# Expert FFN routing phase: zero-filling the tail rows of the expert output buffer in DRAM beside the existing zero-fill of the dispatch buffer

A Trainium2 kernel in raw Bass, reviewed for correctness before it was run.

## The reference

~~~python
import numpy as np
import jax
import jax.numpy as jnp
def _softmax(x, axis=-1):
    return jax.nn.softmax(x, axis=axis)
def _gelu(x):
    return jax.nn.gelu(x, approximate=True)
def _silu(x):
    return jax.nn.silu(x)
def _sigmoid(x):
    return jax.nn.sigmoid(x)
def _layernorm(x, axis=-1, eps=1e-05):
    m = jnp.mean(x, axis=axis, keepdims=True)
    v = jnp.var(x, axis=axis, keepdims=True)
    return (x - m) / jnp.sqrt(v + eps)
def _scatter_add(tgt, idx, src, axis=0):
    return tgt.at[idx].add(src)
def _segment_sum(src, seg, n):
    return jax.ops.segment_sum(src, seg, n)
kernel_name = 'mk_gps_d1_gnn_r32_ebbc3b'
def setup_inputs(seed: int=0):
    np.random.seed(seed)
    _w = jnp.asarray
    def _rec_inputs():
        import jax
        import jax.numpy as jnp
        _gk = jax.random.key(seed)
        x = -8.776e-05 + 1 * jax.random.normal(jax.random.fold_in(_gk, 1), (3125, 256), jnp.float32)
        src = jax.random.randint(jax.random.fold_in(_gk, 2), (50000,), 0, 3125, jnp.int32)
        dst = jnp.minimum((3125 * jax.random.uniform(jax.random.fold_in(_gk, 3), (50000,)) ** 2.0).astype(jnp.int32), 99999)
        _o = jnp.argsort(dst, stable=True)
        src = src[_o]
        dst = dst[_o]
        return (x, src, dst)
    x, src, dst = _rec_inputs()
    def _L0_gnn_setup():
        import jax, jax.numpy as jnp
        import numpy as np
        N_NODES = 625
        N_EDGES = 10000
        D = 256
        N_LAYERS = 3
        BN_EPS = 1e-05
        key = jax.random.key(seed)
        ks = jax.random.split(key, 5)
        x = jax.random.normal(ks[0], (N_NODES, D), dtype=jnp.float32)
        src = jax.random.randint(ks[1], (N_EDGES,), 0, N_NODES)
        dst = jax.random.randint(ks[2], (N_EDGES,), 0, N_NODES)
        scale = 1.0 / np.sqrt(D)
        thetas = jax.random.normal(ks[3], (N_LAYERS, D, D), dtype=jnp.float32) * scale
        phis = jax.random.normal(ks[4], (N_LAYERS, D, D), dtype=jnp.float32) * scale
        gammas = jnp.ones((N_LAYERS, D), dtype=jnp.float32)
        betas = jnp.zeros((N_LAYERS, D), dtype=jnp.float32)
        return {'x': x, 'src': src, 'dst': dst, 'thetas': thetas, 'phis': phis, 'gammas': gammas, 'betas': betas}
    _L0_gnn_all = _L0_gnn_setup()
    _L0_gnn_in = {k: v for k, v in _L0_gnn_all.items() if k in ('thetas', 'phis', 'gammas', 'betas')}
    del _L0_gnn_all
    def _L0_mix_setup():
        import jax, jax.numpy as jnp
        import numpy as np
        D_MODEL = 256
        NUM_HEADS = 8
        DEPTH = D_MODEL // NUM_HEADS
        B, L = (32, 128)
        def _feature_map(x):
            return jax.nn.elu(x) + 1.0
        key = jax.random.key(seed)
        ks = jax.random.split(key, 9)
        sc = 1.0 / np.sqrt(D_MODEL)
        return {'x': jax.random.normal(ks[0], (B, L, D_MODEL), dtype=jnp.float32), 'wq': jax.random.normal(ks[1], (D_MODEL, D_MODEL), dtype=jnp.float32) * sc, 'bq': jnp.zeros((D_MODEL,), dtype=jnp.float32), 'wk': jax.random.normal(ks[2], (D_MODEL, D_MODEL), dtype=jnp.float32) * sc, 'bk': jnp.zeros((D_MODEL,), dtype=jnp.float32), 'wv': jax.random.normal(ks[3], (D_MODEL, D_MODEL), dtype=jnp.float32) * sc, 'bv': jnp.zeros((D_MODEL,), dtype=jnp.float32), 'wo': jax.random.normal(ks[4], (D_MODEL, D_MODEL), dtype=jnp.float32) * sc, 'bo': jnp.zeros((D_MODEL,), dtype=jnp.float32)}
    _L0_mix_all = _L0_mix_setup()
    _L0_mix_in = {k: v for k, v in _L0_mix_all.items() if k in ('wq', 'bq', 'wk', 'bk', 'wv', 'bv', 'wo', 'bo')}
    del _L0_mix_all
    def _L0_ffn_setup():
        import jax, jax.numpy as jnp
        import numpy as np
        E = 8
        K = 2
        D = 256
        H = 512
        DOUT = 256
        EPS = 1e-05
        key = jax.random.key(seed)
        ks = jax.random.split(key, 9)
        s = 0.02
        return {'x': jax.random.normal(ks[0], (4, 256, D), jnp.float32), 'gamma': 1.0 + 0.05 * jax.random.normal(ks[1], (D,), jnp.float32), 'beta': 0.05 * jax.random.normal(ks[2], (D,), jnp.float32), 'Wr': 0.01 * jax.random.normal(ks[3], (D, E), jnp.float32), 'br': jnp.zeros((E,), jnp.float32), 'W1': s * jax.random.normal(ks[4], (E, D, H), jnp.float32), 'b1': s * jax.random.normal(ks[5], (E, H), jnp.float32), 'W2': s * jax.random.normal(ks[6], (E, H, DOUT), jnp.float32), 'b2': s * jax.random.normal(ks[7], (E, DOUT), jnp.float32)}
    _L0_ffn_all = _L0_ffn_setup()
    _L0_ffn_in = {k: v for k, v in _L0_ffn_all.items() if k in ('gamma', 'beta', 'Wr', 'br', 'W1', 'b1', 'W2', 'b2')}
    del _L0_ffn_all
    return {'x': x, 'src': src, 'dst': dst, 'L0_gnn_thetas': _L0_gnn_in['thetas'], 'L0_gnn_phis': _L0_gnn_in['phis'], 'L0_gnn_gammas': _L0_gnn_in['gammas'], 'L0_gnn_betas': _L0_gnn_in['betas'], 'L0_mix_wq': _L0_mix_in['wq'], 'L0_mix_bq': _L0_mix_in['bq'], 'L0_mix_wk': _L0_mix_in['wk'], 'L0_mix_bk': _L0_mix_in['bk'], 'L0_mix_wv': _L0_mix_in['wv'], 'L0_mix_bv': _L0_mix_in['bv'], 'L0_mix_wo': _L0_mix_in['wo'], 'L0_mix_bo': _L0_mix_in['bo'], 'L0_ffn_gamma': _L0_ffn_in['gamma'], 'L0_ffn_beta': _L0_ffn_in['beta'], 'L0_ffn_Wr': _L0_ffn_in['Wr'], 'L0_ffn_br': _L0_ffn_in['br'], 'L0_ffn_W1': _L0_ffn_in['W1'], 'L0_ffn_b1': _L0_ffn_in['b1'], 'L0_ffn_W2': _L0_ffn_in['W2'], 'L0_ffn_b2': _L0_ffn_in['b2']}
def reference(x, src, dst, L0_gnn_thetas, L0_gnn_phis, L0_gnn_gammas, L0_gnn_betas, L0_mix_wq, L0_mix_bq, L0_mix_wk, L0_mix_bk, L0_mix_wv, L0_mix_bv, L0_mix_wo, L0_mix_bo, L0_ffn_gamma, L0_ffn_beta, L0_ffn_Wr, L0_ffn_br, L0_ffn_W1, L0_ffn_b1, L0_ffn_W2, L0_ffn_b2):
    import jax
    import jax.numpy as jnp
    def _L0_gnn_ref(x, src, dst, thetas, phis, gammas, betas):
        import jax, jax.numpy as jnp
        import numpy as np
        N_NODES = 625
        N_EDGES = 10000
        D = 256
        N_LAYERS = 3
        BN_EPS = 1e-05
        N = x.shape[0]
        for l in range(thetas.shape[0]):
            xi = x[src]
            xj = x[dst]
            e = jax.nn.relu((xj - xi) @ thetas[l].T + xi @ phis[l].T)
            agg = jax.ops.segment_max(e, src, num_segments=N)
            agg = jnp.where(agg < -1e+30, 0.0, agg)
            mu = agg.mean(axis=0)
            var = agg.var(axis=0)
            x = jax.nn.relu((agg - mu) * jax.lax.rsqrt(var + BN_EPS) * gammas[l] + betas[l])
        return x
    def _L0_mix_ref(x, wq, bq, wk, bk, wv, bv, wo, bo):
        import jax, jax.numpy as jnp
        import numpy as np
        D_MODEL = 256
        NUM_HEADS = 8
        DEPTH = D_MODEL // NUM_HEADS
        B, L = (32, 128)
        def _feature_map(x):
            return jax.nn.elu(x) + 1.0
        b, l, _ = x.shape
        q = (x @ wq + bq).reshape(b, l, NUM_HEADS, DEPTH)
        k = (x @ wk + bk).reshape(b, l, NUM_HEADS, DEPTH)
        v = (x @ wv + bv).reshape(b, l, NUM_HEADS, DEPTH)
        q = _feature_map(q)
        k = _feature_map(k)
        kv = jnp.einsum('blhd,blhe->bhde', k, v)
        k_sum = jnp.sum(k, axis=1)
        qkv = jnp.einsum('blhd,bhde->blhe', q, kv)
        normalizer = jnp.einsum('blhd,bhd->blh', q, k_sum) + 1e-06
        out = qkv / normalizer[..., None]
        out = out.reshape(b, l, D_MODEL)
        return out @ wo + bo
    def _L0_ffn_ref(x, gamma, beta, Wr, br, W1, b1, W2, b2):
        import jax, jax.numpy as jnp
        import numpy as np
        E = 8
        K = 2
        D = 256
        H = 512
        DOUT = 256
        EPS = 1e-05
        mu = jnp.mean(x, axis=-1, keepdims=True)
        var = jnp.mean(jnp.square(x - mu), axis=-1, keepdims=True)
        xn = (x - mu) * jax.lax.rsqrt(var + EPS) * gamma + beta
        logits = jnp.einsum('bsd,de->bse', xn, Wr) + br
        top_vals, top_idx = jax.lax.top_k(logits, K)
        w = jax.nn.softmax(top_vals, axis=-1)
        w_full = jnp.einsum('bsk,bske->bse', w, jax.nn.one_hot(top_idx, E, dtype=w.dtype))
        y = jnp.zeros(x.shape[:-1] + (DOUT,), x.dtype)
        for e in range(E):
            h = jax.nn.gelu(jnp.einsum('bsd,dh->bsh', xn, W1[e]) + b1[e], approximate=False)
            y_e = jnp.einsum('bsh,hd->bsd', h, W2[e]) + b2[e]
            y = y + y_e * w_full[..., e, None]
        return y
    xn = _layernorm(x, axis=-1)
    x = x + _L0_gnn_ref(xn, src, dst, L0_gnn_thetas, L0_gnn_phis, L0_gnn_gammas, L0_gnn_betas) + _L0_mix_ref(xn[None], L0_mix_wq, L0_mix_bq, L0_mix_wk, L0_mix_bk, L0_mix_wv, L0_mix_bv, L0_mix_wo, L0_mix_bo)[0]
    x = x + _L0_ffn_ref(_layernorm(x, axis=-1)[None], L0_ffn_gamma, L0_ffn_beta, L0_ffn_Wr, L0_ffn_br, L0_ffn_W1, L0_ffn_b1, L0_ffn_W2, L0_ffn_b2)[0]
    return x
_drawn_inputs = setup_inputs
def setup_inputs(seed=0):
    import zlib
    import numpy as np
    out = dict(_drawn_inputs(seed))
    spreads = {'L0_gnn_gammas': (1.0, 0.2),
     'L0_gnn_betas': (0.0, 0.1),
     'L0_mix_bq': (0.0, 2.0),
     'L0_mix_bk': (0.0, 2.0),
     'L0_mix_bv': (0.0, 0.1),
     'L0_mix_bo': (0.0, 0.1),
     'L0_ffn_br': (0.0, 0.1)}
    factors = {'L0_mix_wq': 8.0,
     'L0_mix_wk': 7.467,
     'L0_mix_wv': 3.628,
     'L0_ffn_gamma': 7.822,
     'L0_ffn_beta': 6.592,
     'L0_ffn_b1': 8.0,
     'L0_ffn_b2': 5.477}
    for name, (base, spread) in spreads.items():
        noise = np.random.default_rng([zlib.crc32(name.encode()), seed]).standard_normal(out[name].shape)
        drawn = base * np.exp(spread * noise) if base else spread * noise
        out[name] = jnp.asarray(drawn.astype(out[name].dtype))
    for name, factor in factors.items():
        out[name] = (out[name] * factor).astype(out[name].dtype)
    return out
~~~

## The kernel before

This version passed the check below.

Parts that the change does not touch are left out, as marked.

~~~python
from contextlib import ExitStack
import numpy as np
import concourse.bass as bass
from concourse import mybir
F32 = mybir.dt.float32
F16 = mybir.dt.float16
I32 = mybir.dt.int32
U32 = mybir.dt.uint32
ALU = mybir.AluOpType
ACT = mybir.ActivationFunctionType
AX_X = mybir.AxisListType.X
RMAX = bass.bass_isa.ReduceOp.max
P = 128
N = 3125
D = 256
H2 = D // P
NT = -(-N // P)
NP = NT * P
LAST = N - (NT - 1) * P
NE = 50000
EB = 125
NB = NE // EB
CB = 20
NC = NB // CB
LAYERS = 3
MID = NP // 2
ROWS = NP + 1
K = 8
WIN = 56 * K
NW = -(-(NE + NE // P + 2 * NT) // WIN)
NEG = -3.0e38
DEGCAP = 4095
HEADS = 8
DH = D // HEADS
EXPERTS = 8
HID = 512
EPS = 1e-5
U = 5
def build(nc, t, out, gnn_only=False):
    ctx = ExitStack()
    with ctx:
        def sb(name, shape, dt=F32):
            return ctx.enter_context(nc.sbuf_tensor(name, shape, dt))
        phase_sems = []
        def sem(name):
            phase_sems.append(nc.alloc_semaphore(name=name))
            return phase_sems[-1]
        gather_sems = {}
        def gsem(name):
            if name not in gather_sems:
                gather_sems[name] = nc.alloc_semaphore(name=name)
            return gather_sems[name]
        def end_phase():
# ... lines 54 to 58 left out
            for s in phase_sems:
                nc.release_semaphore(s)
            phase_sems.clear()
        ps = [ctx.enter_context(nc.psum_tensor(f"bank{i}", [P, 512], F32)) for i in range(8)]
        def dram(name, shape, dt=F32):
            return nc.dram_tensor(name, shape, dt).ap()
# ... lines 65 to 70 left out
        held = ctx.enter_context(nc.semaphore("held"))
# ... lines 72 to 85 left out
        def sb2(name, shape, dt=F32):
            return c2.enter_context(nc.sbuf_tensor(name, shape, dt))
# ... lines 88 to 92 left out
        with ExitStack() as c1:
            def sb1(name, shape, dt=F32):
                return c1.enter_context(nc.sbuf_tensor(name, shape, dt))
# ... lines 96 to 143 left out
            with nc.Block() as block:
# ... lines 145 to 219 left out
                def _(dve):
# ... lines 221 to 241 left out
                    dve.wait_ge(made, n_consts)
                    step(dve.tensor_tensor(oh_hi[:], iota[0:EB, 0:NT].unsqueeze(1).broadcast_to([EB, NB, NT]),
                                           hi_e[:].unsqueeze(2).broadcast_to([EB, NB, NT]), ALU.is_equal))
                    with dve.Fori(0, NC // 2) as j:
                        for i in range(2):
                            dve.wait_ge(hist_used, 2 * j + i + 1)
                            dve.tensor_tensor(
                                oh_lo[i][:], iota[0:EB, 0:P].unsqueeze(1).broadcast_to([EB, CB, P]),
                                lo_e[:, bass.ds((2 * j + i) * CB, CB)].unsqueeze(2).broadcast_to([EB, CB, P]),
                                ALU.is_equal).then_inc(oh_ready, 1)
                    dve.wait_ge(degree_ready, 1)
# ... lines 253 to 258 left out
                    step(dve.tensor_copy(idv[:], idf[:]))
                    step(dve.tensor_copy(xin[:, :, D:D + 1].bitcast(I32), idv[:].unsqueeze(2)))
                    dve.wait_ge(key_loaded, 16)
                    for h in range(NT):
# ... lines 263 to 270 left out
                    shape = [P, NT, NT]
                    step(dve.tensor_tensor(sel3[:], iota[:, 0:NT].unsqueeze(2).broadcast_to(shape),
                                           tq_f[:, 0, :].unsqueeze(1).broadcast_to(shape), ALU.is_equal))
                    step(dve.tensor_tensor(sel3[:], sel3[:], deg[:].unsqueeze(1).broadcast_to(shape), ALU.mult))
                    step(dve.tensor_reduce(tmax[:], sel3[:], AX_X, ALU.max))
                    dve.sem_inc(tmax_ready, 1)
                    dve.wait_ge(tmax_done, 1)
                    step(dve.memset(slotbase[:, 0:1], 0.0))
                    step(dve.tensor_tensor_scan(slotbase[:, 1:NT + 1], tmax_all[:], zeros25[:], 0.0, ALU.add, ALU.add))
                    step(dve.tensor_tensor(sel3[:], iota[:, 0:NT].unsqueeze(1).broadcast_to(shape),
                                           tq_f[:, 0, :].unsqueeze(2).broadcast_to(shape), ALU.is_equal))
                    step(dve.tensor_tensor(sel3[:], sel3[:], slotbase[:, 0:NT].unsqueeze(1).broadcast_to(shape), ALU.mult))
                    step(dve.tensor_reduce(nbase[:], sel3[:], AX_X, ALU.add))
                    spw = WIN // K
# ... lines 285 to 296 left out
        with ExitStack() as c3:
            def sb3(name, shape, dt=F32):
                return c3.enter_context(nc.sbuf_tensor(name, shape, dt))
# ... lines 300 to 308 left out
            RG = 5
# ... lines 310 to 329 left out
            with nc.Block() as block:
# ... lines 331 to 394 left out
                def _(dve):
# ... lines 396 to 408 left out
                    for h in range(NT):
                        dve.tensor_tensor_scan(xpre[:, 1:NB, h], hist[:, 0:NB - 1, h],
                                               zscan[:].broadcast_to([P, NB - 1]), nbase[:, h:h + 1],
                                               ALU.add, ALU.add)
                    dve.wait_ge(made2, 3)
# ... lines 414 to 416 left out
                    QD = CB // 4
                    NSTEP = 6
                    with dve.Fori(0, windows) as w:
                        with dve.Fori(0, NC // 2) as j:
                            for i in range(2):
# ... lines 422 to 431 left out
                                for qd in range(QD):
                                    dve.wait_ge(eq_ready, cc * QD + qd + 1)
                                    dve.tensor_tensor(eqm[qd % 2][:], ps[qd % 2][0:EB, 0:4 * EB]
                                                      .rearrange("p (a b) -> p a b", a=4),
                                                      earlier[:].unsqueeze(1).broadcast_to([EB, 4, EB]),
                                                      ALU.mult).then_inc(eq_masked, 1)
                                dve.wait_ge(r_ready, cc + 1)
                                for hb in range(2):
                                    c0 = bass.ds((2 * j + i) * CB + hb * (CB // 2), CB // 2)
                                    ins = dve.tensor_tensor(
                                        rm[hb][:], ps[2 + 2 * i + hb][0:EB, 0:CB * NT]
                                        .rearrange("p (a c b) -> p a c b", c=2, b=NT),
                                        oh_hi[:, c0, :].unsqueeze(2).broadcast_to([EB, CB // 2, 2, NT]), ALU.mult)
                                ins.then_inc(r_read, 1)
                                dve.wait_ge(r_read, cc + 2)
# ... lines 447 to 458 left out
                        dve.tensor_scalar(tab_i[:], ps[7][:, 0:WIN], float(MID), None, ALU.add).then_inc(win_read, 1)
                        dve.tensor_tensor(tcmp[:], slotbase[0:WIN // 4, 1:NT].unsqueeze(1).broadcast_to([WIN // 4, 4, NT - 1]),
                                          gnum[:].unsqueeze(2).broadcast_to([WIN // 4, 4, NT - 1]),
                                          ALU.is_le).then_inc(table_chain, 1)
                        dve.wait_ge(table_chain, w * 2 + 1)
# ... lines 464 to 473 left out
        def sb4(name, shape, dt=F32):
            return c4.enter_context(nc.sbuf_tensor(name, shape, dt))
# ... lines 476 to 531 left out
        with ExitStack() as c5:
            def sb5(name, shape, dt=F32):
                return c5.enter_context(nc.sbuf_tensor(name, shape, dt))
            QC = 400
            NQ = NP // QC
# ... lines 537 to 555 left out
            with ExitStack() as c6:
                def sb6(name, shape, dt=F32):
                    return c6.enter_context(nc.sbuf_tensor(name, shape, dt))
# ... lines 559 to 676 left out
            kb = [c7.enter_context(nc.sbuf_tensor(f"kb{k}", [P, 2 * D], F32)) for k in range(U)]
            ke = [c7.enter_context(nc.sbuf_tensor(f"ke{k}", [P, D], F32)) for k in range(U)]
            vf = [c7.enter_context(nc.sbuf_tensor(f"vf{k}", [P, H2, P + 1], F32)) for k in range(U)]
# ... lines 680 to 759 left out
            qe = [c8.enter_context(nc.sbuf_tensor(f"qe{k}", [P, QC], F32)) for k in range(2)]
# ... lines 761 to 842 left out
        HK = K // 2
# ... lines 844 to 897 left out
            bstats = sb4(f"bstats_{l}", [P, H2, 7, 6])
            bmv = sb4(f"bmv_{l}", [P, H2, 2])
            scale = sb4(f"scale_{l}", [P, H2])
            shift = sb4(f"shift_{l}", [P, H2])
            rows = ProjectRows(l + 1) if l + 1 < LAYERS else None
            if rows is None:
                y_ready, y_turned, y_added = sem("y_ready"), sem("y_turned"), sem("y_added")
                out_ready = sem("out_ready")
            with nc.Block() as block:
                @block.tensor
                def _(pe):
                    def body(i, k, again):
                        pe.wait_ge(sum_ready, i * U + k + 1)
                        if again:
                            pe.wait_ge(agg_copied, (i - 1) * U + k + 1)
                        for h in range(H2):
                            mm = pe.transpose(ps[k][:, h * P:(h + 1) * P], st[k][:, h * P:(h + 1) * P], ident[:])
                        mm.then_inc(sum_turned, 1)
                    tile_loop(pe, body)
                    pe.wait_ge(agg_copied, NT)
                    if rows:
                        rows.tensor(pe)
                    else:
                        def body(i, k, again):
                            pe.wait_ge(out_ready, i * U + k + 1)
                            if again:
                                pe.wait_ge(y_added, (i - 1) * U + k + 1)
                            for h in range(H2):
                                mm = pe.transpose(ps[k][:, h * P:(h + 1) * P], xs[k][:, h, :], ident[:])
                            mm.then_inc(y_turned, 1)
                        tile_loop(pe, body)
                @block.scalar
                def _(act):
                    def body(i, k, again):
                        act.wait_ge(sum_turned, i * U + k + 1)
                        act.activation(agg_t[:, :, bass.ds((i * U + k) * P, P)],
                                       ps[k][:, 0:D].rearrange("p (h q) -> p h q", h=H2), ACT.Relu
                                       ).then_inc(agg_copied, 1)
                    tile_loop(act, body)
                    act.wait_ge(bvar_ready, 1)
                    act.activation(scale[:], scale[:], ACT.Sqrt).then_inc(bstd_ready, 1)
                    act.wait_ge(bn_ready, 1)
                    def body(i, k, again):
                        if again:
                            act.wait_ge(rows.ab_ready if rows else y_turned, (i - 1) * U + k + 1)
                        for h in range(H2):
                            ins = act.activation(xs[k][:, h, :], agg_t[:, h, bass.ds((i * U + k) * P, P)], ACT.Relu,
                                                 bias=shift[:, h:h + 1], scale=scale[:, h:h + 1])
                        ins.then_inc(rows.in_ready if rows else y_ready, 1)
                    tile_loop(act, body)
                @block.vector
                def _(dve):
                    def body(i, k, again):
                        if again:
                            dve.wait_ge(sum_turned, (i - 1) * U + k + 1)
                        n = i * U + k
                        dve.tensor_tensor(st[k][:], best[:, bass.ds(n * D, D)], flat(b_rows[:, bass.ds(n, 1), :]),
                                          ALU.add).then_inc(sum_ready, 1)
                    tile_loop(dve, body)
                    dve.wait_ge(agg_copied, NT)
                    count = [0]
                    def step(ins):
                        ins.then_inc(dve5, 1)
                        count[0] += 1
                        dve.wait_ge(dve5, count[0])
                    for h in range(H2):
                        for j in range(7):
                            ins = dve.bn_stats(bstats[:, h, j, :], agg_t[:, h, j * 512:min(j * 512 + 512, N)])
                    step(ins)
                    for h in range(H2):
                        ins = dve.bn_aggr(bmv[:, h, :], flat(bstats[:, h]))
                    step(ins)
                    dve.tensor_scalar(scale[:], bmv[:, :, 1], EPS, None, ALU.add).then_inc(bvar_ready, 1)
                    dve.wait_ge(bstd_ready, 1)
                    step(dve.reciprocal(scale[:], scale[:]))
                    step(dve.tensor_tensor(scale[:], scale[:], bn_w[:, 0, l, :], ALU.mult))
                    step(dve.tensor_tensor(shift[:], bmv[:, :, 0], scale[:], ALU.mult))
                    dve.tensor_tensor(shift[:], bn_w[:, 1, l, :], shift[:], ALU.subtract).then_inc(bn_ready, 1)
                    if rows:
                        rows.vector(dve)
                    else:
                        def body(i, k, again):
                            n = i * U + k
                            dve.wait_ge(y_ready, n + 1)
                            dve.tensor_tensor(xs[k][:], xs[k][:], f_t[:, :, bass.ds(n * P, P)], ALU.add
                                              ).then_inc(out_ready, 1)
                            if k:
                                add(i, k - 1)
                            if k == U - 1:
                                add(i, k)
                        def add(i, k):
                            n = i * U + k
                            dve.wait_ge(y_turned, n + 1)
                            m = flat(xin[:, bass.ds(n, 1), 0:D])
                            dve.tensor_tensor(m, m, ps[k][:, 0:D], ALU.add).then_inc(y_added, 1)
                        tile_loop(dve, body)
                if rows:
                    block.gpsimd(rows.gpsimd)
            end_phase()
        c4.close()
        ET = (2 * N) // P + EXPERTS
        c9 = ExitStack()
        ctx.callback(c9.close)
        def sb9(name, shape, dt=F32):
            return c9.enter_context(nc.sbuf_tensor(name, shape, dt))
        HC = HID // P
        w1 = sb9("w1", [P, EXPERTS, H2, HID])
        w2 = sb9("w2", [P, EXPERTS, HC, D])
        b1 = sb9("b1", [P, EXPERTS, HID])
        b2 = sb9("b2", [P, EXPERTS, D])
        place = [sb9(f"place{i}", [P, NT], I32) for i in range(2)]
        weight = sb9("weight", [P, 2, NT])
        expert_of = sb9("expert_of", [1, 64], I32)
        npairs = sb9("npairs", [1, 1], I32)
        w_loaded, routed, y_stored_all = sem("w_loaded"), sem("routed"), sem("y_stored_all")
        xb_dram = dram("xb_dram", ((ET + 2) * P, D))
        y_dram = dram("y_dram", ((ET + 2) * P, D))
        with ExitStack() as c10:
            def sb10(name, shape, dt=F32):
                return c10.enter_context(nc.sbuf_tensor(name, shape, dt))
            xb = sb10("xb", [P, NT, D])
            w_r = sb10("w_r", [P, H2, EXPERTS])
            b_r = sb10("b_r", [P, EXPERTS])
            gam = sb10("gam", [P, D])
            bet = sb10("bet", [P, D])
            zrow = sb10("zrow", [P, D])
            stats5 = sb10("stats5", [P, 2, NT, 6])
            mv5 = sb10("mv5", [P, 2, NT, 2])
            rstd5 = sb10("rstd5", [P, 2, NT])
            xt5 = [sb10(f"xt5_{k}", [P, H2, P]) for k in range(U)]
            xrow5 = [sb10(f"xrow5_{k}", [P, D]) for k in range(U)]
            logit = sb10("logit", [P, NT, EXPERTS])
            oh = [sb10(f"oh{i}", [P, NT, EXPERTS]) for i in range(2)]
            work = sb10("work", [P, NT, EXPERTS])
            top = [sb10(f"top{i}", [P, NT]) for i in range(2)]
            which = sb10("which", [P, NT])
            valid = sb10("valid", [P, 1])
            before = sb10("before", [P, P])
            ones = sb10("ones", [P, P])
            both = sb10("both", [P, NT, EXPERTS])
            prefix = sb10("prefix", [P, NT + 1, EXPERTS])
            cnt_i = sb10("cnt_i", [P, 2, EXPERTS], I32)
            tiles_f = sb10("tiles_f", [P, EXPERTS])
            tbase = sb10("tbase", [P, EXPERTS + 1])
            place_f = sb10("place_f", [P, NT])
            jcmp = sb10("jcmp", [1, 64, EXPERTS - 1])
            jsum = sb10("jsum", [1, 64])
            jp = sb10("jp", [1, 2])
            jp_i = sb10("jp_i", [1, 2], I32)
            iota_e = sb10("iota_e", [P, EXPERTS])
            iota_j = sb10("iota_j", [1, 64])
            made5, dve5, small_loaded, zero_stored = sem("made5"), sem("dve5x"), sem("small_loaded"), sem("zero_stored")
            var_ready, std_ready, xb_ready, xb_turned, xt_ready, logit_ready, logit_read = (
                sem(s) for s in ("var_ready5", "std_ready5", "xb_ready", "xb_turned", "xt_ready", "logit_ready",
                                 "logit_read"))
            both_ready, counted, diff_ready, exp_ready, placed, sent = (
                (gsem if s == "sent" else sem)(s)
                for s in ("both_ready", "counted", "diff_ready", "exp_ready", "placed", "sent"))
            with nc.Block() as block:
                @block.sync
                def _(sp):
                    sp.dma_start(w_r[:], t["L0_ffn_Wr"].rearrange("(h p) e -> p h e", p=P)).then_inc(small_loaded, 16)
                    sp.dma_start(b_r[:], t["L0_ffn_br"].partition_broadcast(P)).then_inc(small_loaded, 16)
                    sp.dma_start(gam[:], t["L0_ffn_gamma"].partition_broadcast(P)).then_inc(small_loaded, 16)
                    sp.dma_start(bet[:], t["L0_ffn_beta"].partition_broadcast(P)).then_inc(small_loaded, 16)
                    sp.wait_ge(made5, 1)
                    for j in range(0, ET + 2, NT):
                        m = min(NT, ET + 2 - j)
                        sp.dma_start(xb_dram[j * P:(j + m) * P, :].rearrange("(p a) d -> p a d", a=m),
                                     zrow[:].unsqueeze(1).broadcast_to([P, m, D])).then_inc(zero_stored, 16)
                    for e in range(EXPERTS):
                        sp.dma_start(w1[:, e], t["L0_ffn_W1"][e].rearrange("(h p) o -> p h o", p=P)).then_inc(w_loaded, 16)
                        sp.dma_start(w2[:, e], t["L0_ffn_W2"][e].rearrange("(h p) o -> p h o", p=P)).then_inc(w_loaded, 16)
                    sp.dma_start(flat(b1[:]), t["L0_ffn_b1"].rearrange("e o -> (e o)").partition_broadcast(P)
                                 ).then_inc(w_loaded, 16)
                    sp.dma_start(flat(b2[:]), t["L0_ffn_b2"].rearrange("e o -> (e o)").partition_broadcast(P)
                                 ).then_inc(w_loaded, 16)
                    sp.wait_ge(w_loaded, 16 * (2 * EXPERTS + 2))
                    sp.wait_ge(zero_stored, 16 * (-(-(ET + 2) // NT)))
                    sp.wait_ge(sent, 16 * 2 * NT)
                @block.gpsimd
                def _(pool):
                    pool.memset(zrow[:], 0.0).then_inc(made5, 1)
                    pool.memset(before[:], 1.0).then_inc(made5, 1)
                    pool.wait_ge(made5, 2)
                    pool.affine_select(out=before[:], in_=before[:], compare_op=ALU.is_gt, fill=0.0, base=0,
                                       pattern=[[1, P]], channel_multiplier=-1).then_inc(made5, 1)
                    pool.memset(ones[:], 1.0).then_inc(made5, 1)
                    pool.iota(iota_e[:], [[1, EXPERTS]], base=0, channel_multiplier=0,
                              allow_small_or_imprecise_dtypes=True).then_inc(made5, 1)
                    pool.iota(iota_j[:], [[1, 64]], base=0, channel_multiplier=0,
                              allow_small_or_imprecise_dtypes=True).then_inc(made5, 1)
                    pool.wait_ge(zero_stored, 16 * (-(-(ET + 2) // NT)))
                    pool.wait_ge(placed, 2)
                    for n in range(NT):
                        r = P if n < NT - 1 else LAST
                        for i in range(2):
                            pool.indirect_dma_start(
                                xb_dram, bass.IndirectOffsetOnAxis(ap=place[i][0:r, n:n + 1].bitcast(U32), axis=0),
                                xb[0:r, n, :], None).then_inc(sent, 16)
                @block.tensor
                def _(pe):
                    pe.wait_ge(small_loaded, 64)
                    def front(i, k, again):
                        pe.wait_ge(xb_ready, i * U + k + 1)
                        if again:
                            pe.wait_ge(xt_ready, (i - 1) * U + k + 1)
                        for h in range(H2):
                            mm = pe.transpose(ps[k][:, h * P:(h + 1) * P], xrow5[k][:, h * P:(h + 1) * P],
                                              ident[:])
                        mm.then_inc(xb_turned, 1)
                    def body(i, k, again):
                        front(i, k, again)
                        if k:
                            back(i, k - 1, again)
                        if k == U - 1:
                            back(i, k, again)
                    def back(i, k, again):
                        pe.wait_ge(xt_ready, i * U + k + 1)
                        if again:
                            pe.wait_ge(logit_read, (i - 1) * U + k + 1)
                        for h in range(H2):
                            mm = pe.matmul(ps[k][:, D:D + EXPERTS], xt5[k][:, h, :], w_r[:, h, :], start=h == 0,
                                           stop=h == 1)
                        mm.then_inc(logit_ready, 1)
                    tile_loop(pe, body)
                    pe.wait_ge(made5, 6)
                    pe.wait_ge(both_ready, 1)
                    pe.matmul(ps[5][:, 0:NT * EXPERTS], before[:], flat(both[:]))
                    pe.matmul(ps[6][:, 0:NT * EXPERTS], ones[:], flat(both[:])).then_inc(counted, 1)
                @block.scalar
                def _(act):
                    for i in range(2):
                        act.wait_ge(var_ready, i + 1)
                        act.activation(rstd5[:, i, :], rstd5[:, i, :], ACT.Sqrt).then_inc(std_ready, 1)
                    def body(i, k, again):
                        n = i * U + k
                        act.wait_ge(xb_turned, n + 1)
                        if again:
                            act.wait_ge(logit_ready, (i - 1) * U + k + 1)
                        act.copy(flat(xt5[k][:]), ps[k][:, 0:D]).then_inc(xt_ready, 1)
                    tile_loop(act, body)
                    act.wait_ge(diff_ready, 1)
                    act.activation(weight[:, 1, :], weight[:, 0, :], ACT.Exp).then_inc(exp_ready, 1)
                @block.vector
                def _(dve):
                    count = [0]
                    def step(ins):
                        ins.then_inc(dve5, 1)
                        count[0] += 1
                        dve.wait_ge(dve5, count[0])
                    dve.wait_ge(small_loaded, 64)
                    for m in range(2):
                        x_in = (xin, xb)[m]
                        for n in range(NT):
                            ins = dve.bn_stats(stats5[:, m, n, :], x_in[:, n, 0:D])
                        step(ins)
                        for n in range(NT):
                            ins = dve.bn_aggr(mv5[:, m, n, :], stats5[:, m, n, :])
                        step(ins)
                        dve.tensor_scalar(rstd5[:, m, :], mv5[:, m, :, 1], EPS, None, ALU.add).then_inc(var_ready, 1)
                        dve.wait_ge(std_ready, m + 1)
                        step(dve.reciprocal(rstd5[:, m, :], rstd5[:, m, :]))
                        for n in range(NT):
                            ins = dve.tensor_scalar(xb[:, n, :], x_in[:, n, 0:D], mv5[:, m, n, 0:1],
                                                    rstd5[:, m, n:n + 1], ALU.subtract, ALU.mult)
                        step(ins)
                    rows3 = [P, NT, D]
                    step(dve.tensor_tensor(xb[:], xb[:], gam[:].unsqueeze(1).broadcast_to(rows3), ALU.mult))
                    step(dve.tensor_tensor(xb[:], xb[:], bet[:].unsqueeze(1).broadcast_to(rows3), ALU.add))
                    def body(i, k, again):
                        n = i * U + k
                        if again:
                            dve.wait_ge(xb_turned, (i - 1) * U + k + 1)
                        dve.tensor_copy(xrow5[k][:], flat(xb[:, bass.ds(n, 1), :])).then_inc(xb_ready, 1)
                        if k:
                            read(i, k - 1)
                        if k == U - 1:
                            read(i, k)
                    def read(i, k):
                        n = i * U + k
                        dve.wait_ge(logit_ready, n + 1)
                        dve.tensor_tensor(flat(logit[:, bass.ds(n, 1), :]), ps[k][:, D:D + EXPERTS], b_r[:], ALU.add
                                          ).then_inc(logit_read, 1)
                    tile_loop(dve, body)
                    dve.wait_ge(logit_read, NT)
                    dve.wait_ge(made5, 6)
                    sh = [P, NT, EXPERTS]
                    e_bc = iota_e[:].unsqueeze(1).broadcast_to(sh)
                    for i in range(2):
                        step(dve.tensor_reduce(top[i][:], logit[:], AX_X, ALU.max))
                        step(dve.tensor_tensor(work[:], logit[:], top[i][:].unsqueeze(2).broadcast_to(sh), ALU.is_lt))
                        step(dve.scalar_tensor_tensor(work[:], work[:], float(EXPERTS), e_bc, ALU.mult, ALU.add))
                        step(dve.tensor_reduce(which[:], work[:], AX_X, ALU.min))
                        step(dve.tensor_tensor(oh[i][:], e_bc, which[:].unsqueeze(2).broadcast_to(sh), ALU.is_equal))
                        if i == 0:
                            step(dve.scalar_tensor_tensor(logit[:], oh[0][:], NEG, logit[:], ALU.mult, ALU.add))
                    step(dve.tensor_scalar(valid[:], iota_p[:], float(LAST), None, ALU.is_lt))
                    for i in range(2):
                        step(dve.tensor_scalar(oh[i][:, NT - 1, :], oh[i][:, NT - 1, :], valid[:, 0:1], None, ALU.mult))
                    dve.tensor_tensor(weight[:, 0, :], top[1][:], top[0][:], ALU.subtract).then_inc(diff_ready, 1)
                    dve.tensor_tensor(both[:], oh[0][:], oh[1][:], ALU.add).then_inc(both_ready, 1)
                    dve.wait_ge(exp_ready, 1)
                    step(dve.tensor_scalar(weight[:, 0, :], weight[:, 1, :], 1.0, None, ALU.add))
                    step(dve.reciprocal(weight[:, 0, :], weight[:, 0, :]))
                    step(dve.tensor_tensor(weight[:, 1, :], weight[:, 1, :], weight[:, 0, :], ALU.mult))
                    dve.wait_ge(counted, 1)
                    step(dve.memset(prefix[:], 0.0))
                    step(dve.tensor_copy(work[:], ps[6][:, 0:NT * EXPERTS].rearrange("p (a b) -> p a b", b=EXPERTS)))
                    zcol = prefix[:, 0:1, 0:1].rearrange("p a b -> p (a b)").broadcast_to([P, NT])
                    for e in range(EXPERTS):
                        ins = dve.tensor_tensor_scan(prefix[:, 1:NT + 1, e], work[:, :, e], zcol, 0.0, ALU.add, ALU.add)
                    step(ins)
                    step(dve.tensor_scalar(tiles_f[:], prefix[:, NT, :], float(P - 1), None, ALU.add))
                    step(dve.tensor_copy(cnt_i[:, 0, :], tiles_f[:]))
                    step(dve.tensor_scalar(cnt_i[:, 1, :], cnt_i[:, 0, :], 7, None, ALU.logical_shift_right))
                    step(dve.tensor_copy(tiles_f[:], cnt_i[:, 1, :]))
                    step(dve.memset(tbase[:], 0.0))
                    step(dve.tensor_tensor_scan(tbase[:, 1:EXPERTS + 1], tiles_f[:], zcol[:, 0:EXPERTS], 0.0, ALU.add, ALU.add))
                    step(dve.scalar_tensor_tensor(work[:], tbase[:, 0:EXPERTS].unsqueeze(1).broadcast_to(sh), float(P),
                                                  prefix[:, 0:NT, :], ALU.mult, ALU.add))
                    step(dve.tensor_tensor(work[:], work[:], ps[5][:, 0:NT * EXPERTS].rearrange(
                        "p (a b) -> p a b", b=EXPERTS), ALU.add))
                    for i in range(2):
                        step(dve.tensor_tensor(oh[i][:], oh[i][:], work[:], ALU.mult))
                        step(dve.tensor_reduce(place_f[:], oh[i][:], AX_X, ALU.add))
                        step(dve.tensor_copy(place[i][:], place_f[:]))
                        dve.sem_inc(placed, 1)
                    shj = [1, 64, EXPERTS - 1]
                    step(dve.tensor_tensor(jcmp[:], tbase[0:1, 1:EXPERTS].unsqueeze(1).broadcast_to(shj),
                                           iota_j[:].unsqueeze(2).broadcast_to(shj), ALU.is_le))
                    step(dve.tensor_reduce(jsum[:], jcmp[:], AX_X, ALU.add))
                    step(dve.tensor_copy(expert_of[:], jsum[:]))
                    step(dve.tensor_scalar(jp[:, 0:1], tbase[0:1, EXPERTS:EXPERTS + 1], 1.0, None, ALU.add))
                    step(dve.tensor_copy(jp_i[:, 0:1], jp[:, 0:1]))
                    step(dve.tensor_scalar(npairs[:], jp_i[:, 0:1], 1, None, ALU.logical_shift_right))
        with ExitStack() as c11:
            def ring2(name, shape):
                return [c11.enter_context(nc.sbuf_tensor(f"{name}{k}", shape, F32)) for k in range(2)]
            row5 = ring2("row5_", [P, D])
            xt = ring2("xt", [P, H2, P])
            hb = ring2("hb", [P, HID])
            hg = ring2("hg", [P, HID])
            ht = ring2("ht", [P, HC, P])
            yo = ring2("yo", [P, D])
            row_loaded = [sem(f"row_loaded{k}") for k in range(2)]
            y_stored = [sem(f"y_stored{k}") for k in range(2)]
            xt_turned, xt_ready, h_ready, h_biased, h_ready2, h_turned, ht_ready, y_ready, y_biased = (
                sem(s) for s in ("xt_turned6", "xt_ready6", "h_ready", "h_biased", "h_done", "h_turned", "ht_ready",
                                 "y_ready6", "y_biased"))
            with nc.Block() as block:
                def loop(eng, front, back):
                    pairs = eng.value_load(npairs[0:1, 0:1], min_val=1, max_val=ET // 2)
                    front(0, 0, False)
                    front(1, 1, False)
# ... lines 1253 to 1261 left out
                def _(sp):
# ... lines 1263 to 1266 left out
                    def back(j, k, again):
                        hold(sp, y_biased, j + 1)
                        sp.dma_start(y_dram[bass.ds(j * P, P), :], yo[k][:]).then_inc(y_stored[k], 16)
                    loop(sp, front, back)
                    for k in range(2):
                        pairs = sp.value_load(npairs[0:1, 0:1], min_val=1, max_val=ET // 2)
                        hold(sp, y_stored[k], pairs * 16)
                @block.tensor
# ... lines 1275 to 1342 left out
        with ExitStack() as c12:
            RY = 4
            got = [[c12.enter_context(nc.sbuf_tensor(f"got{i}_{k}", [P, D], F32)) for k in range(RY)] for i in range(2)]
            fetched = [[gsem(f"fetched{i}_{k}") for k in range(RY)] for i in range(2)]
            summed, half, out_stored = sem("summed"), sem("half"), gsem("out_stored")
            with nc.Block() as block:
                @block.gpsimd
                def _(pool):
# ... lines 1351 to 1356 left out
                    for n in range(NT):
# ... lines 1358 to 1360 left out
                        for i in range(2):
                            pool.indirect_dma_start(
                                got[i][k][0:r, :], None, y_dram,
                                bass.IndirectOffsetOnAxis(ap=place[i][0:r, n:n + 1].bitcast(U32), axis=0)
                            ).then_inc(fetched[i][k], 16)
# ... lines 1366 to 1382 left out
NAMES = ["x", "src", "dst", "L0_gnn_thetas", "L0_gnn_phis", "L0_gnn_gammas", "L0_gnn_betas",
         "L0_mix_wq", "L0_mix_bq", "L0_mix_wk", "L0_mix_bk", "L0_mix_wv", "L0_mix_bv", "L0_mix_wo", "L0_mix_bo",
         "L0_ffn_gamma", "L0_ffn_beta", "L0_ffn_Wr", "L0_ffn_br", "L0_ffn_W1", "L0_ffn_b1", "L0_ffn_W2", "L0_ffn_b2"]
def kernel(**inputs):
# ... lines 1387 to 1390 left out
    for name in NAMES:
        a = np.ascontiguousarray(inputs[name])
        arrays[f"in_{name}"] = a
        t[name] = nc.dram_tensor(f"in_{name}", a.shape, mybir.dt.from_np(a.dtype), kind="ExternalInput").ap()
    out = nc.dram_tensor("out", (N, D), F32, kind="ExternalOutput").ap()
# ... lines 1396 to 1398 left out
~~~

## The change

The routing phase already clears `xb_dram`, so that slots of an expert tile that no token fills hold zeros. The change also clears the rows of `y_dram` that lie past the tiles that are always in use, from row `full * P` to the end, so that no output row is left unwritten whatever the expert counts turn out to be. The clear is one more DMA from `zrow` on the SP queue, counted on `zero_stored`. SP's closing wait is raised by one DMA to cover it.

~~~diff
--- before.py
+++ after.py
@@ -1064,17 +1064,21 @@
                     for j in range(0, ET + 2, NT):
                         m = min(NT, ET + 2 - j)
                         sp.dma_start(xb_dram[j * P:(j + m) * P, :].rearrange("(p a) d -> p a d", a=m),
                                      zrow[:].unsqueeze(1).broadcast_to([P, m, D])).then_inc(zero_stored, 16)
+                    full = 2 * N // P
+                    m = ET + 2 - full
+                    sp.dma_start(y_dram[full * P:(ET + 2) * P, :].rearrange("(p a) d -> p a d", a=m),
+                                 zrow[:].unsqueeze(1).broadcast_to([P, m, D])).then_inc(zero_stored, 16)
                     for e in range(EXPERTS):
                         sp.dma_start(w1[:, e], t["L0_ffn_W1"][e].rearrange("(h p) o -> p h o", p=P)).then_inc(w_loaded, 16)
                         sp.dma_start(w2[:, e], t["L0_ffn_W2"][e].rearrange("(h p) o -> p h o", p=P)).then_inc(w_loaded, 16)
                     sp.dma_start(flat(b1[:]), t["L0_ffn_b1"].rearrange("e o -> (e o)").partition_broadcast(P)
                                  ).then_inc(w_loaded, 16)
                     sp.dma_start(flat(b2[:]), t["L0_ffn_b2"].rearrange("e o -> (e o)").partition_broadcast(P)
                                  ).then_inc(w_loaded, 16)
                     sp.wait_ge(w_loaded, 16 * (2 * EXPERTS + 2))
-                    sp.wait_ge(zero_stored, 16 * (-(-(ET + 2) // NT)))
+                    sp.wait_ge(zero_stored, 16 * (-(-(ET + 2) // NT) + 1))
                     sp.wait_ge(sent, 16 * 2 * NT)
                 @block.gpsimd
                 def _(pool):
                     pool.memset(zrow[:], 0.0).then_inc(made5, 1)
~~~

## The check

The check is the build for the chip, then a run in the instruction-level simulator with its race detector on. The run must end, and the outputs must be finite and agree with the reference within bounds. The ways it can end:

A. it passes
B. a data race: two accesses to the same memory (SBUF, PSUM or DRAM) that nothing orders, a PSUM bank conflict among them
C. a semaphore race: a wait that different increments can meet, or an increment or clear that is not ordered with a wait and can change what the wait sees
D. deadlock or hang: instructions wait on each other for ever, whether the build finds the cycle, the simulator stops, or the run times out
E. NaN or inf turns up in an output or on the way
F. wrong values: finite, but they differ from the reference by more than the check allows
G. a read of memory that was never written or still holds another tile's data, or an access out of bounds
H. the build refuses the kernel: no space, an operand or instruction that the hardware rules do not allow, or a check of the builder such as low-precision accumulation
I. the chip stops the program with an error

## The review, before the run

**Sizes.** `ET = (2 * N) // P + EXPERTS` is 48 + 8 = 56, so both DRAM buffers have 58 × 128 = 7424 rows. `full = 2 * N // P` is 48 and `m` is 10. The slice is rows 6144 to 7424, which is 1280 = 128 × 10 rows, so the rearrange with `a=m` divides exactly and stays in bounds. The source `zrow[:].unsqueeze(1).broadcast_to([P, m, D])` has the same shape and dtype and the same form as the existing clears. Safe.

**`zrow`.** Pool writes it once, and SP issues the clears after `sp.wait_ge(made5, 1)`. The first increment of `made5` comes from that memset. The new DMA only reads `zrow`, beside other readers. SP's raised wait keeps the block open until the read is over, before `c10` gives the space back. Safe.

**`y_dram`.** Nothing else in this block touches it. The expert loop writes it in the next block, and the final gather reads it later. SP ends this block with `sp.wait_ge(zero_stored, 16 * (-(-(ET + 2) // NT) + 1))`, which is 64 and equals the sum of all four DMAs. The zeros have therefore landed before expert tiles 48 and up overwrite them. Safe.

**`zero_stored`, counted.** The clearing loop runs for j = 0, 25, 50, which is three DMAs with m = 25, 25, 8 and 48 increments. The new DMA takes the total to 64. There are two waiters:
- SP waits for 64, the full total. Safe.
- Pool still has `pool.wait_ge(zero_stored, 16 * (-(-(ET + 2) // NT)))`, which is 48. Before the change 48 was the full total and could only mean that all three clears had landed. Now it is an intermediate value on a semaphore shared by four DMAs in flight.

SP issues the fourth DMA straight after the third, with no wait between them. The Trainium skill's DMA page explains the +16 as up to sixteen engines each posting +1 as their part lands. It also says that completion is not FIFO per issuing engine, and that a wait for an intermediate count can be filled by a later DMA's early increments. Here 12 increments from the `y_dram` clear with 36 of 48 from the `xb_dram` clears also make 48. Treating each DMA as one +16 leaves the same ambiguity: any three of the four satisfy the wait.

**What that wait protects.** After it, Pool scatters token rows into `xb_dram` with `pool.indirect_dma_start(xb_dram, ...)`. A clear of `xb_dram` still in flight could overwrite a scattered row with zeros. The other guard, `pool.wait_ge(placed, 2)`, comes from VectorE, whose chain never waits on `zero_stored`. In time `placed` probably comes long after the clears, so the values would probably be right in a run, but no line orders the two. The phase's other DMA semaphores, `small_loaded` (64), `w_loaded` (288) and `sent` (800), are each waited on only at their full total. The expert loop keeps one semaphore per slot in `row_loaded` and `y_stored`. Pool's wait is now the exception.

**Other checks.** `sent` has 2 × 25 increments of 16, matching `16 * 2 * NT`. `made5` still has six increments. No wait asks for more than its supply, and SP issues all four clears ahead of its raised wait, held only by `made5`, so the change adds no deadlock. No PSUM bank, SBUF allocation or arithmetic changes. Zeros are finite, and tiles that hold tokens are overwritten later.

**Least trusted place.** Pool's unchanged wait for 48 of 64. A race detector should report the ambiguous wait itself. It might instead report the unordered pair of writes to `xb_dram`, or accept the case if it takes one queue's DMAs as ordered.

Chances: A 11%, B 16%, C 68%, D 1%, E 1%, F 1%, G 1%, H 1%, I 0%.

Forecast: C

## The result

The version failed with a semaphore race.

~~~text
SemaphoreRace: Pool (I-7119) waits for semaphore $107 zero_stored >= 48, which can be met by SP (I-7084) (incremented it to 16), SP (I-7085) (incremented it to 32), SP (I-7086) (incremented it to 48) and also by SP (I-7085) (incremented it to 32), SP (I-7086) (incremented it to 48), SP (I-7087) (incremented it to 64): on hardware the wait may pass after either.
~~~

## The repair

A later version passed the same check. Against the failing version:

~~~diff
--- before.py
+++ after.py
@@ -1085,19 +1085,19 @@
                     pool.memset(before[:], 1.0).then_inc(made5, 1)
                     pool.wait_ge(made5, 2)
                     pool.affine_select(out=before[:], in_=before[:], compare_op=ALU.is_gt, fill=0.0, base=0,
                                        pattern=[[1, P]], channel_multiplier=-1).then_inc(made5, 1)
                     pool.memset(ones[:], 1.0).then_inc(made5, 1)
                     pool.iota(iota_e[:], [[1, EXPERTS]], base=0, channel_multiplier=0,
                               allow_small_or_imprecise_dtypes=True).then_inc(made5, 1)
                     pool.iota(iota_j[:], [[1, 64]], base=0, channel_multiplier=0,
                               allow_small_or_imprecise_dtypes=True).then_inc(made5, 1)
-                    pool.wait_ge(zero_stored, 16 * (-(-(ET + 2) // NT)))
+                    pool.wait_ge(zero_stored, 16 * (-(-(ET + 2) // NT) + 1))
                     pool.wait_ge(placed, 2)
                     for n in range(NT):
                         r = P if n < NT - 1 else LAST
                         for i in range(2):
                             pool.indirect_dma_start(
                                 xb_dram, bass.IndirectOffsetOnAxis(ap=place[i][0:r, n:n + 1].bitcast(U32), axis=0),
                                 xb[0:r, n, :], None).then_inc(sent, 16)
                 @block.tensor
                 def _(pe):
~~~

## Why

**The fault.** The change adds a fourth DMA to `zero_stored` and raises only one of its two waits.

The clearing loop `for j in range(0, ET + 2, NT):` runs with `ET + 2` = 58 and `NT` = 25, so j = 0, 25, 50. That is three DMAs and 48 increments. The new `sp.dma_start(y_dram[full * P:(ET + 2) * P, :]...)` follows with `.then_inc(zero_stored, 16)`, and the total becomes 64.

SP's closing wait became `16 * (-(-(ET + 2) // NT) + 1)`, which is 64. Pool's wait stayed `pool.wait_ge(zero_stored, 16 * (-(-(ET + 2) // NT)))`, which is 48.

**How the message follows.** SP issues the four DMAs in code order with no wait between them, so all four can be in flight together. The message lists them with the running values 16, 32, 48 and 64. Counted in that order, I-7084 to I-7086 are the trips j = 0, 25 and 50, and I-7087 is the new `y_dram` clear.

Before the change 48 was the whole supply, so Pool's wait could end only when all three `xb_dram` clears had landed. Now 48 is three quarters of the supply. The checker names two sets that reach it: I-7084, I-7085, I-7086, and I-7085, I-7086, I-7087.

The second set leaves out I-7084, the j = 0 clear of `xb_dram`. Pool could then pass the wait while that clear is still writing, and scatter into `xb_dram` under it. The other guard, `pool.wait_ge(placed, 2)`, does not help. VectorE raises `placed`, and nothing in VectorE's own stream waits on `zero_stored`.

**The repair.** It changes one line: Pool's wait gains `+ 1` and asks for 64. Only all four DMAs together supply 64, so the wait has a single meaning again. It also once more orders every `xb_dram` clear before the scatter.

This is a cure. The ordering that the old code had is restored, and the later version passed the same check.

Its side effect is that Pool now also waits for the `y_dram` clear, which the scatter does not need. Giving the new DMA a semaphore of its own, waited on by SP, would leave Pool's wait at 48 and correct. That alternative was not run.

The rest of the addition is not at fault: the slice of 1280 rows, the source view of `zrow` and SP's wait for 64 all stand unchanged in the passing version.

**What is not settled.** The run does not show whether the checker would also have reported the two unordered writes to `xb_dram`, nor whether the values would have come out right. Nor does it show that the new clear is needed, since the version without it passed the same check.

## On a chip

It could do harm on a chip: a late zero-fill of `xb_dram` could overwrite a token row that Pool has already scattered, and that token would reach its expert as zeros. The Trainium skill's DMA page supports the hazard, since it says that DMAs from one engine need not complete in order and that an intermediate semaphore value does not tell which bytes have landed. Whether the timing ever allows it here is not shown: no chip run is printed, and Pool also waits for `placed`, which depends on a long VectorE chain.

## The review in hindsight

The review was right in both letter and cause. The deciding step was to list every waiter on `zero_stored` against the new total of 64, not just the one the change edits. That gave "Now it is an intermediate value on a semaphore shared by four DMAs in flight."

Its remark that "any three of the four satisfy the wait" matches the message, which names two such sets of three. It also looked for another line that might order the clears before the scatter, and found that the chain behind `placed` never waits on `zero_stored`. That ruled out `placed` as the ordering; the review still left open a pass if the checker took one queue's DMAs as ordered.

It kept open that the checker might report the pair of writes to `xb_dram` instead. The run shows that the ambiguous wait was what was reported.

## What to carry to other kernels

When a DMA is added to a semaphore that already has waiters, find every wait on that semaphore on every engine and compare each with the new total. A wait that used to be the full count turns into an intermediate one, and if nothing holds the new DMA back until that wait has passed, or until all the DMAs that the wait counts have landed, its increments can meet the wait in place of an earlier DMA's, even when one engine issues them all. Where that is so, raise the wait to the new total, as the passing repair did, after checking that the new DMA's issue does not itself depend on that wait, since raising it would then hang.
